# A change to a kernel

A Trainium2 kernel in Tile for eight cores. Each change is traced through the code before it is run; then its result is given, and at the end why.

## The inputs

From the reference program:

~~~python
kernel_name = 'mk_decoder_preln_d1_seqx_r4_855813'
~~~

The reference program's inputs, by name, type and shape, before any split over the cores:

~~~text
x: bfloat16 [8, 112, 512]
ctx_512: bfloat16 [8, 375, 128]
L0_attn_Wq: bfloat16 [512, 512]
L0_attn_bq: bfloat16 [512]
L0_attn_Wk: bfloat16 [512, 512]
L0_attn_bk: bfloat16 [512]
L0_attn_Wv: bfloat16 [512, 512]
L0_attn_bv: bfloat16 [512]
L0_attn_Wo: bfloat16 [512, 512]
L0_attn_bo: bfloat16 [512]
L0_xattn_Wq: bfloat16 [512, 512]
L0_xattn_Wkv_expand: bfloat16 [1024, 128]
L0_xattn_Wout: bfloat16 [512, 512]
L0_ffn_w_gating: bfloat16 [2, 512, 2048]
L0_ffn_w_linear: bfloat16 [2048, 512]
~~~

## The kernel

This version passes the check below.

~~~python
import numpy as np
import ml_dtypes
from concourse import mybir
from concourse.libnrt import PhysicalAddress, get_dma_mask_from_physical, logical_to_physical_core_id
from concourse.kernels.custom_comms.operand import DstId, remote_transfer
A = mybir.AluOpType
F = mybir.ActivationFunctionType
BF = mybir.dt.bfloat16
F32 = mybir.dt.float32
F16 = mybir.dt.float16
I16 = mybir.dt.int16
ET = mybir.EngineType
T = 112
E = 512
SC = 1.0 / float(np.sqrt(32.0))
ALL = ("core_a", "core_b", "hbm")
def input_shard_spec():
    return {
        "x": (ALL, None, None),
        "ctx_512": (ALL, None, None),
        "L0_xattn_Wq": (("core_a", "core_b"), "hbm"),
        "L0_xattn_Wout": (("core_a", "core_b"), "hbm"),
        "L0_xattn_Wkv_expand": (ALL, None),
        "L0_ffn_w_gating": (None, None, ALL),
        "L0_ffn_w_linear": (ALL, None),
    }
def _consts():
    p = np.arange(128)
    bf = ml_dtypes.bfloat16
    eye = np.eye(128, dtype=np.float32)
    perm = np.zeros((128, 128), np.float16)
    perm[p, p ^ 1] = 1.0
    pos = np.arange(T, dtype=np.float32)[None, :]
    theta = np.power(np.float32(10000.0), -(((p % 32) // 2) * 2).astype(np.float32) / 32)[:, None]
    cos = np.cos(pos * theta).astype(np.float16)
    sin = (np.sin(pos * theta) * np.where(p % 2 == 0, 1.0, -1.0)[:, None]).astype(np.float16)
    q = p[:, None]
    k = np.arange(T)[None, :]
    m = np.where(k > q, -1e30, 0.0).astype(bf)
    mt = np.where(q > k, 0.0, 2.0).astype(np.float16)
    a = np.concatenate([eye.astype(np.float16).view(np.int16), eye.astype(bf).view(np.int16)], axis=1)
    b = np.concatenate([x.view(np.int16) for x in (perm, cos, sin)], axis=1)
    d = np.concatenate([x.view(np.int16) for x in ((-eye).astype(bf), m, mt)], axis=1)
    return [np.ascontiguousarray(t) for t in (a, b, d, eye)]
def kernel(tc, ins, outs):
    nc = tc.nc
    V, S, P, PE, SY = nc.vector, nc.scalar, nc.gpsimd, nc.tensor, nc.sync
    out = outs[0]
    tabs = _consts()
    ca_d, cb_d, cd_d, ce_d = [nc.inline_tensor(t, name=f"ctab_{i}") for i, t in enumerate(tabs)]
    with tc.sbuf_pool(name="sb", bufs=1) as sb, tc.psum_pool(name="ps", bufs=1) as psp:
        def bank(i, shape, dt=F32):
            return psp.tile(shape, dt, tag=f"b{i}", name=f"b{i}", bufs=1)
        xin = sb.tile([T, E], BF, name="xin")
        ca = sb.tile([128, tabs[0].shape[1]], I16, name="ca")
        cbt = sb.tile([128, tabs[1].shape[1]], I16, name="cbt")
        cdt = sb.tile([128, tabs[2].shape[1]], I16, name="cdt")
        i32 = sb.tile([128, 128], F32, name="i32")
        wq = sb.tile([128, 4, E], BF, name="wq")
        wk = sb.tile([128, 4, E], BF, name="wk")
        wv = [sb.tile([128, 2, E], BF, name=f"wv{i}") for i in range(2)]
        wo = sb.tile([128, 4, E], BF, name="wo")
        brow = [sb.tile([128, E], BF, name=f"brow{i}") for i in range(2)]
        sel = sb.tile([128, 2, T], F16, name="sel")
        ctx = sb.tile([T, 128], BF, name="ctx")
        xw_in = sb.tile([128, 5, 128], BF, name="xw_in")
        xw_raw = sb.tile([128, 5, 128], BF, name="xw_raw")
        g_raw = sb.tile([128, 2, 4, 256], BF, name="g_raw")
        l_raw = sb.tile([128, 2, E], BF, name="l_raw")
        g_q = [sb.tile([128, 2, 4, 128], BF, name=f"g_q{h}") for h in range(2)]
        l_q = [sb.tile([128, E], BF, name=f"l_q{h}") for h in range(2)]
        xw = sb.tile([128, 8, 5, 128], BF, name="xw")
        gw = [sb.tile([128, 8, 2, 4, 128], BF, name=f"gw{h}") for h in range(2)]
        lw = [sb.tile([128, 8, E], BF, name=f"lw{h}") for h in range(2)]
        fin = [sb.tile([T, 8, 256], BF, name=f"fin{i}") for i in range(2)]
        fo = [sb.tile([T, 256], BF, name=f"fo{i}") for i in range(2)]
        wz = sb.tile([128, E], F16, name="wz")
        mhalf = sb.tile([128, 1], F32, name="mhalf")
        eps = sb.tile([128, 1], F32, name="eps")
        scr = sb.tile([1, 1], F32, name="scr")
        v1 = sb.tile([T, 16, 33], F16, name="v1")
        v2 = sb.tile([T, 16, 33], F16, name="v2")
        ident, identb = ca[:, 0:128].bitcast(F16), ca[:, 128:256].bitcast(BF)
        perm = cbt[:, 0:128].bitcast(F16)
        cos, sin = cbt[:, 128:240].bitcast(F16), cbt[:, 240:352].bitcast(F16)
        negi = cdt[:, 0:128].bitcast(BF)
        mask, cap = cdt[:, 128:240].bitcast(BF), cdt[:, 240:352].bitcast(F16)
        xr = []
        hs = [slice(0, 256), slice(256, 512)]
        def warm(b, n, cols=E):
            t = bank(b, [128, E])
            for _ in range(n):
                PE.matmul(t[:, 0:cols], lhsT=wz[:, 0:128], rhs=wz[:, 0:cols], start=True, stop=True)
        def fillx(n):
            for i in range(n):
                PE.matmul(xr[i % 2][:], lhsT=wz[:, 0:T], rhs=wz[:, 0:256], start=False, stop=False, skip_group_check=True)
        def ln_stats(srcs, on_act, mid=None):
            n = len(srcs)
            st = sb.tile([T, n, V.BN_STATS_DIM], F32, name="st", bufs=3)
            mv = sb.tile([T, 2], F32, name="mv", bufs=3)
            ve = sb.tile([T, 1], F32, name="ve", bufs=3)
            rstd = sb.tile([T, 1], F32, name="rstd", bufs=3)
            for i, x in enumerate(srcs):
                V.bn_stats(out=st[:, i], in_=x)
            V.bn_aggr(out=mv[:], in_=st[:])
            if on_act:
                S.activation(out=ve[:], in_=mv[:, 1:2], func=F.Sqrt, bias=eps[0:T], scale=1.0)
                if mid is not None:
                    mid(mv[:, 0:1])
                V.reciprocal(out=rstd[:], in_=ve[:])
            else:
                V.tensor_scalar(out=ve[:], in0=mv[:, 1:2], scalar1=1e-5, scalar2=None, op0=A.add)
                P.tensor_tensor(out=rstd[:], in0=ve[:], in1=mhalf[0:T], op=A.pow)
            return mv[:, 0:1], rstd[:, 0:1]
        def center(xr, mean, name):
            xc = [sb.tile([T, 256], F16, name=f"{name}{i}") for i in range(2)]
            V.tensor_scalar(out=xc[0][:], in0=xr[0][:], scalar1=mean, scalar2=None, op0=A.subtract)
            S.activation(out=xc[1][:], in_=xr[1][:], func=F.Identity, bias=mean, scale=-1.0)
            return xc
        def transpose_signed(xc, dst, b0, b1):
            for i, b in enumerate((b0, b1)):
                tp = bank(b, [128, 2, T])
                for c in range(2):
                    PE.matmul(tp[:, c, :], lhsT=xc[i][:, c * 128:(c + 1) * 128], rhs=(identb, negi)[i][0:T, 0:T], start=True, stop=True)
                if isinstance(dst, list):
                    (S.copy if i == 0 else V.tensor_copy)(out=dst[i][:], in_=tp[:])
                else:
                    (V.tensor_copy if i == 0 else S.copy)(out=dst[:, 2 * i:2 * i + 2, :], in_=tp[:])
        def row_bcast(rstd, b):
            rb = bank(b, [128, T])
            PE.matmul(rb[:], lhsT=rstd.to_broadcast([T, 128]), rhs=i32[0:T, 0:T], start=True, stop=True)
            rbs = sb.tile([128, T], F32, name="rbs")
            S.copy(out=rbs[:], in_=rb[:])
            return rbs
        def transpose4(src, dst, b0, b1):
            for i, b in enumerate((b0, b1)):
                tp = bank(b, [128, 2, T], F16)
                for c in range(2):
                    cc_ = 2 * i + c
                    PE.transpose(tp[:, c, :], src[:, cc_ * 128:(cc_ + 1) * 128], ident[0:T, 0:T])
                (V.tensor_copy if i == 0 else S.copy)(out=dst[:, 2 * i:2 * i + 2, :], in_=tp[:])
        def qa(src, t1):
            V.tensor_scalar(out=t1.bitcast(I16), in0=src.bitcast(I16), scalar1=0x7F80, scalar2=0x0040, op0=A.bitwise_and, op1=A.bitwise_or)
            V.tensor_scalar(out=t1, in0=t1, scalar1=1.5 * 2 ** -6, scalar2=16.0, op0=A.max, op1=A.mult)
        def open_bank(b, m):
            t = bank(b, [T, 4, T])
            PE.matmul(t[:], lhsT=identb[0:T, 0:T], rhs=m[0:T].unsqueeze(1).to_broadcast([T, 4, T]), start=True, stop=False)
            return t
        def attend(sg, qt, kt, vt, pfx, tb, pb, ob, hooks):
            nm = sb.tile([T, 16], BF, name="nm" + pfx)
            pt = sb.tile([T, 4, 4, T], F16, name="pt" + pfx)
            o = sb.tile([T, 4, 4, 32], F16, name="o" + pfx)
            tg = [None] * 4
            po = [None] * 2
            def mm_s(js):
                for c in range(4):
                    for j in js:
                        PE.matmul(sg[j][:, c, :], lhsT=qt[32 * j:32 * j + 32, c, :], rhs=kt[32 * j:32 * j + 32, c, :], start=False, stop=(c == 3))
            def mm_t(js):
                for j in js:
                    tg[j] = bank(tb[j], [T, 4, T])
                for c in range(4):
                    for j in js:
                        PE.matmul(tg[j][:, c, :], lhsT=kt[32 * j:32 * j + 32, c, :], rhs=qt[32 * j:32 * j + 32, c, :], start=(c == 0), stop=False, skip_group_check=True)
            def maxes(js):
                for j in js:
                    V.tensor_reduce(out=nm[:, 4 * j:4 * j + 4], in_=sg[j][:], axis=mybir.AxisListType.X, op=A.max)
            def close_t(j):
                for c in range(4):
                    i = 4 * j + c
                    PE.matmul(tg[j][:, c, :], lhsT=nm[:, i:i + 1].to_broadcast([T, T]), rhs=negi[0:T, 0:T], start=False, stop=(c == 3), skip_group_check=True)
                S.activation(out=pt[:, j], in_=tg[j][:], func=F.Exp, scale=SC)
            def causal(eng, j):
                eng.tensor_tensor(out=pt[:, j], in0=pt[:, j], in1=cap[0:T].unsqueeze(1).to_broadcast([T, 4, T]), op=A.min)
            def pv(j):
                for c in range(4):
                    PE.matmul(po[j // 2][:, j % 2, c, :], lhsT=pt[:, j, c, :], rhs=vt[:, 4 * c + j, :], start=True, stop=True)
            rec = [sb.tile([T, 2, 4], F32, name=f"rec{pfx}{i}") for i in range(2)]
            def recip(half):
                V.reciprocal(out=rec[half][:], in_=po[half][:, :, :, 32])
            def norm(half):
                V.tensor_tensor(out=o[:, :, 2 * half:2 * half + 2, :].rearrange("p c j d -> p j c d"), in0=po[half][:, :, :, 0:32], in1=rec[half][:].unsqueeze(3).to_broadcast([T, 2, 4, 32]), op=A.mult)
            hooks[0](mm_s, mm_t, close_t, maxes)
            for j in range(4):
                causal(V, j)
                if j == 3:
                    recip(0)
                if j % 2 == 0:
                    po[j // 2] = bank(pb[j // 2], [T, 2, 4, 33])
                pv(j)
                if j % 2 == 1:
                    hooks[1 + j // 2]()
            norm(0)
            recip(1)
            norm(1)
            hooks[3]()
            ot = sb.tile([128, 4, T], F16, name="ot" + pfx)
            transpose4(o[:].rearrange("p a b c -> p (a b c)"), ot, ob[0], ob[1])
            hooks[4]()
            return ot
        def w4(k):
            return ins[k][:, :].rearrange("(c p) e -> p c e", p=128)
        V.memset(wz[:], 0.0)
        V.memset(brow[0][:], 0.0)
        V.memset(mhalf[:], -0.5)
        V.memset(eps[:], 1e-5)
        V.memset(brow[1][:], 0.0)
        P.memset(sel[:], 0.0)
        for i in range(2):
            P.memset(sel[32 * i:32 * i + 1, i, :], 1.0)
        V.memset(v1[:, :, 32:33], 1.0)
        V.memset(v2[:, :, 32:33], 1.0)
        P.memset(fin[0][:], 0.0)
        V.memset(fin[1][:], 0.0)
        def bias_load(eng, i):
            eng.dma_start(out=brow[i // 2][32 * (i % 2):32 * (i % 2) + 1, :], in_=ins["L0_attn_" + ("bq", "bk", "bv", "bo")[i]][None, :])
        SY.dma_start(out=xin[:], in_=ins["x"][0])
        SY.dma_start(out=wq[:], in_=w4("L0_attn_Wq"))
        bias_load(S, 0)
        SY.dma_start(out=ca[:], in_=ca_d[:, :])
        bias_load(S, 1)
        S.activation(out=scr[:], in_=eps[0:1], func=F.Sqrt)
        SY.dma_start(out=wk[:], in_=w4("L0_attn_Wk"))
        SY.dma_start(out=cbt[:], in_=cb_d[:, :])
        SY.dma_start(out=xw_raw[:, 0:2, :], in_=ins["L0_xattn_Wq"][:, :].rearrange("o (c i) -> o c i", c=2))
        SY.dma_start(out=xw_raw[:, 2:4, :], in_=ins["L0_xattn_Wout"][:, :].rearrange("o (c i) -> o c i", c=2))
        SY.dma_start(out=xw_raw[:, 4, :], in_=ins["L0_xattn_Wkv_expand"][:, :])
        SY.dma_start(out=wv[0][:], in_=w4("L0_attn_Wv")[:, 0:2])
        SY.dma_start(out=cdt[:], in_=cd_d[:, :])
        bias_load(SY, 2)
        SY.dma_start(out=wv[1][:], in_=w4("L0_attn_Wv")[:, 2:4])
        G = ins["L0_ffn_w_gating"]
        for i in range(2):
            SY.dma_start(out=g_raw[:, i], in_=G[i].rearrange("(c p) h -> p c h", p=128))
        bias_load(SY, 3)
        SY.dma_start(out=wo[:], in_=w4("L0_attn_Wo"))
        SY.dma_start(out=ctx[:], in_=ins["ctx_512"][0, 0:T, :])
        with tc.collective(replica_groups=[list(range(8))], shared_outs=[xw[:], gw[0][:], gw[1][:], lw[0][:], lw[1][:], fin[0][:], fin[1][:]], sems=7) as cc, \
                tc.manual_schedule(engines={ET.PE, ET.DVE, ET.Activation, ET.Pool}):
            rs = cc.sems
            t1s = {}
            def piece(k):
                if k[0] == "g":
                    _, h, i = k
                    return g_raw[:, i, :, h * 128:(h + 1) * 128], g_q[h][:, i]
                h = k[1]
                return l_raw[:, h].rearrange("p (a b) -> p a b", a=4), l_q[h][:].rearrange("p (a b) -> p a b", a=4)
            def wqa(*k):
                t1s[k] = sb.tile([128, 4, 128], BF, name="wq1", bufs=6)
                qa(piece(k)[0], t1s[k][:])
            def wqb(eng, *k):
                t2 = sb.tile([128, 4, 128], BF, name="wq2", bufs=4)
                src, dst = piece(k)
                eng.tensor_tensor(out=t2[:], in0=t1s[k][:], in1=src, op=A.add)
                eng.tensor_tensor(out=dst, in0=t2[:], in1=t1s[k][:], op=A.subtract)
            def send_g(h):
                cc.remote_dma_broadcast_einops(gw[h][:], g_q[h][:], remote_sem=rs[1 + h], repeat="R p a b c -> S p R a b c")
            def send_l(h):
                cc.remote_dma_broadcast_einops(lw[h][:], l_q[h][:], remote_sem=rs[3 + h], repeat="R p a -> S p R a")
            warm(5, 8)
            mean, rstd = ln_stats([xin[:]], True)
            S.activation(out=scr[:], in_=mhalf[0:1], func=F.Exp)
            xn = sb.tile([T, E], F16, name="xn1")
            V.tensor_scalar(out=xn[:], in0=xin[:], scalar1=mean, scalar2=rstd, op0=A.subtract, op1=A.mult)
            xt = sb.tile([128, 4, T], F16, name="xt1")
            transpose4(xn, xt, 0, 1)
            pqk = []
            for w, bi, bk in ((wq, 0, (2, 3)), (wk, 1, (5, 0))):
                for i in range(2):
                    pq = bank(bk[i], [128, 2, T])
                    for mm in range(2):
                        m = 2 * i + mm
                        PE.matmul(pq[:, mm, :], lhsT=brow[0][:, m * 128:(m + 1) * 128], rhs=sel[:, bi, :], start=True, stop=False)
                        for c in range(4):
                            PE.matmul(pq[:, mm, :], lhsT=w[:, c, m * 128:(m + 1) * 128], rhs=xt[:, c, :], start=False, stop=(c == 3))
                    pqk.append(pq)
            cosb, sinb = [t.unsqueeze(1).to_broadcast([128, 2, T]) for t in (cos, sin)]
            qs, m1, m2 = [[sb.tile([128, 2, T], F16, name=f"{nm}{i}") for i in range(4)] for nm in ("qs", "m1_", "m2_")]
            qr = [sb.tile([128, 4, T], F16, name=f"qr{i}") for i in range(2)]
            for i in range(4):
                S.copy(out=qs[i][:], in_=pqk[i][:])
                V.tensor_tensor(out=m2[i][:], in0=qs[i][:], in1=sinb, op=A.mult)
                V.tensor_tensor(out=m1[i][:], in0=qs[i][:], in1=cosb, op=A.mult)
            tw = bank(4, [128, 5, 128], BF)
            for i in range(5):
                PE.transpose(tw[:, i, :], xw_raw[:, i, :], identb)
            S.copy(out=xw_in[:], in_=tw[:])
            def rope(dst, i):
                PE.matmul(dst, lhsT=perm, rhs=m2[i][:], start=True, stop=False)
                PE.matmul(dst, lhsT=ident, rhs=m1[i][:], start=False, stop=True)
            prq = bank(1, [128, 4, T])
            for i in range(2):
                rope(prq[:, 2 * i:2 * i + 2], i)
            S.copy(out=qr[0][:], in_=prq[:])
            sg = [open_bank(b, mask) for b in (2, 3)]
            prk = [bank(b, [128, 2, T]) for b in ("A", "B")]
            for i in range(2):
                rope(prk[i][:], 2 + i)
            V.tensor_copy(out=qr[1][:, 0:2], in_=prk[0][:])
            S.copy(out=qr[1][:, 2:4], in_=prk[1][:])
            sg += [open_bank(b, mask) for b in (5, 0)]
            pvv = [None]
            def vmm(c):
                if c == 0:
                    pvv[0] = bank("B", [T, E])
                PE.matmul(pvv[0][:], lhsT=xt[:, c, :], rhs=wv[c // 2][:, c % 2, :], start=(c == 0), stop=(c == 3))
            S.dma_start(out=l_raw[:], in_=ins["L0_ffn_w_linear"][:, :].rearrange("(h p) e -> p h e", p=128))
            S.dma_start(out=i32[:], in_=ce_d[:, :])
            cc.remote_dma_broadcast_einops(xw[:], xw_in[:], remote_sem=rs[0], repeat="R p a b -> S p R a b")
            bvc = sb.tile([128, 4], BF, name="bvc")
            def h0(mm_s, mm_t, close_t, maxes):
                mm_s(range(4))
                mm_t([0, 1, 2])
                maxes(range(4))
                vmm(0)
                vmm(1)
                close_t(0)
                vmm(2)
                vmm(3)
                S.copy(out=v1[:, :, 0:32], in_=pvv[0][:].rearrange("p (a b) -> p a b", a=16))
                close_t(1)
                mm_t([3])
                close_t(2)
                close_t(3)
                bvp = bank(0, [128, 4])
                for c in range(4):
                    PE.matmul(bvp[:, c:c + 1], lhsT=brow[1][:, c * 128:(c + 1) * 128], rhs=sel[:, 0, 0:1], start=True, stop=True)
                S.copy(out=bvc[:], in_=bvp[:])
                xr.extend([bank("A", [T, 256]), bank("B", [T, 256])])
                for i in range(2):
                    PE.matmul(xr[i][:], lhsT=identb[0:T, 0:T], rhs=xin[:, hs[i]], start=True, stop=False, skip_group_check=True)
                    PE.matmul(xr[i][:], lhsT=sel[:, 1, :], rhs=brow[1][:, hs[i]], start=False, stop=False, skip_group_check=True)
            def bvo(i, cs):
                for c in cs:
                    PE.matmul(xr[i][:], lhsT=bvc[:, c:c + 1].to_broadcast([128, T]), rhs=wo[:, c, hs[i]], start=False, stop=False, skip_group_check=True)
            def h1():
                bvo(0, (0, 1))
            def h2():
                bvo(0, (2, 3))
                bvo(1, (0, 1, 2, 3))
            def h4():
                fillx(2)
                wqa("g", 0, 0)
                wqb(P, "g", 0, 0)
                wqa("g", 0, 1)
            no = lambda: None
            ot = attend(sg, qr[0], qr[1], v1, "a", (1, "A", 4, 2), (3, 5), (1, 4), (h0, h1, h2, no, h4))
            for i in range(2):
                for c in range(4):
                    PE.matmul(xr[i][:], lhsT=ot[:, c, :], rhs=wo[:, c, hs[i]], start=False, stop=(c == 3), skip_group_check=True)
            mean, rstd = ln_stats([xr[0][:], xr[1][:]], False)
            tcx = bank(0, [128, T], BF)
            PE.transpose(tcx[:], ctx[:], identb[0:T, 0:T])
            ctxt = sb.tile([128, T], BF, name="ctxt")
            S.copy(out=ctxt[:], in_=tcx[:])
            sg = [open_bank(b, mask) for b in (1, 2)]
            cc.wait_inc(rs[0], 16, acquire=[xw[:]])
            pk = bank(0, [128, 4, T])
            for m in range(4):
                PE.matmul(pk[:, m, :], lhsT=xw[:, m, 4, :], rhs=ctxt[:], start=True, stop=True)
            pv2 = bank(5, [T, 4, 128])
            PE.matmul(pv2[:], lhsT=ctxt[:], rhs=xw[:, 4:8, 4, :], start=True, stop=True)
            warm(3, 1)
            xc = center(xr, mean, "xc2")
            wqa("l", 0)
            k2 = sb.tile([128, 4, T], F16, name="k2")
            S.copy(out=k2[:], in_=pk[:])
            S.copy(out=v2[:, :, 0:32], in_=pv2[:].rearrange("p a (b c) -> p (a b) c", b=4))
            xt2 = sb.tile([128, 4, T], F16, name="xt2")
            transpose_signed(xc, xt2, 3, 4)
            sg.append(open_bank(5, mask))
            wqb(P, "g", 0, 1)
            send_g(0)
            for i in range(2):
                wqa("g", 1, i)
                wqb(P, "g", 1, i)
            send_g(1)
            wqb(P, "l", 0)
            send_l(0)
            q2 = sb.tile([128, 4, T], F16, name="q2")
            for i in range(2):
                pq = bank(3 + i, [128, 2, T])
                for mm in range(2):
                    m = 2 * i + mm
                    for c in range(4):
                        PE.matmul(pq[:, mm, :], lhsT=xw[:, 2 * m + c // 2, c % 2, :], rhs=xt2[:, c, :], start=(c == 0), stop=(c == 3))
                if i == 0:
                    rbs = row_bcast(rstd, 0)
                V.tensor_tensor(out=q2[:, 2 * i:2 * i + 2], in0=pq[:], in1=rbs[:].unsqueeze(1).to_broadcast([128, 2, T]), op=A.mult)
            sg.append(open_bank(0, mask))
            def g0(mm_s, mm_t, close_t, maxes):
                mm_s(range(4))
                mm_t([0, 1])
                maxes(range(4))
                fillx(4)
                close_t(0)
                fillx(1)
                close_t(1)
                mm_t([2, 3])
                close_t(2)
                close_t(3)
                fillx(4)
            def g1():
                fillx(3)
            def g2():
                fillx(5)
            def g3():
                wqa("l", 1)
                wqb(P, "l", 1)
                send_l(1)
            def g4():
                fillx(2)
            ot2 = attend(sg, q2, k2, v2, "b", (3, 4, 1, 2), (0, 5), (3, 4), (g0, g1, g2, g3, g4))
            S.activation(out=scr[:], in_=eps[0:1], func=F.Sqrt)
            xwo = xw[:].rearrange("p (m two) a b -> p m two a b", two=2)
            for i in range(2):
                for c in range(4):
                    PE.matmul(xr[i][:].rearrange("p (a b) -> p a b", a=2), lhsT=ot2[:, c, :], rhs=xwo[:, 2 * i:2 * i + 2, c // 2, 2 + c % 2, :], start=False, stop=(c == 3), skip_group_check=True)
            c3 = []
            mean, rstd = ln_stats([xr[0][:], xr[1][:]], True, lambda m: c3.append(center(xr, m, 'xc3')))
            warm(2, 7)
            xc = c3[0]
            u1 = [sb.tile([T, 256], F16, name=f"u1{i}") for i in range(2)]
            u2 = [sb.tile([T, 256], F16, name=f"u2{i}") for i in range(2)]
            xq = [sb.tile([T, 256], F16, name=f"xq{i}") for i in range(2)]
            V.tensor_scalar(out=xc[0][:], in0=xc[0][:], scalar1=rstd, scalar2=None, op0=A.mult)
            S.activation(out=xc[1][:], in_=xc[1][:], func=F.Copy, scale=rstd)
            S.activation(out=scr[:], in_=mhalf[0:1], func=F.Gelu_apprx_tanh)
            for i in range(2):
                V.tensor_scalar(out=u1[i][:].bitcast(I16), in0=xc[i][:].bitcast(I16), scalar1=0x7C00, scalar2=None, op0=A.bitwise_and)
            for i in range(2):
                V.tensor_scalar(out=u1[i][:], in0=u1[i][:], scalar1=2.0 ** -6, scalar2=1.5 * 2 ** 7, op0=A.max, op1=A.mult)
            for i in range(2):
                V.tensor_tensor(out=u2[i][:], in0=u1[i][:], in1=xc[i][:], op=A.add)
            for i in range(2):
                V.tensor_tensor(out=xq[i][:], in0=u2[i][:], in1=u1[i][:], op=A.subtract)
            warm(3, 4)
            xt3 = [sb.tile([128, 2, T], F16, name=f"xt3{i}") for i in range(2)]
            transpose_signed(xq, xt3, 0, 1)
            for h in range(2):
                cc.wait_inc(rs[1 + h], 16, acquire=[gw[h][:]])
            for h in range(2):
                cc.wait_inc(rs[3 + h], 16, acquire=[lw[h][:]])
            grp = [(0, 0, 4), (0, 4, 4), (1, 0, 3), (1, 3, 3), (1, 6, 2)]
            gb = [(2, 3), (4, 5), (0, 1), (2, 3), (4, 5)]
            aqs = []
            def lin(n, i):
                h, a0, na = grp[n]
                for a in range(na):
                    PE.matmul(xr[i][:], lhsT=aqs[n][:, a, :], rhs=lw[h][:, a0 + a, hs[i]], start=False, stop=(n == 4 and a == na - 1), skip_group_check=True)
            acts = []
            def gate(n):
                h, a0, na = grp[n]
                pg, pf = [bank(b, [128, na, T]) for b in gb[n]]
                for i, pp in ((0, pg), (1, pf)):
                    if n == 0 and i == 0:
                        for cp in range(2):
                            for a in range(na):
                                for c in (2 * cp, 2 * cp + 1):
                                    PE.matmul(pp[:, a, :], lhsT=gw[h][:, a0 + a, i, c, :], rhs=xt3[cp][:, c % 2, :], start=(a == 0 and c == 0), stop=(c == 3), skip_group_check=True)
                        continue
                    for a in range(na):
                        for c in range(4):
                            PE.matmul(pp[:, a, :], lhsT=gw[h][:, a0 + a, i, c, :], rhs=xt3[c // 2][:, c % 2, :], start=(c == 0), stop=(c == 3))
                gl, ac, t1, t2 = [sb.tile([128, na, T], BF, name=f"{nm}{na}", bufs=2) for nm in ("gl", "ac", "fa", "fb")]
                aq = sb.tile([128, na, T], BF, name=f"aq{n}")
                S.activation(out=gl[:], in_=pg[:], func=F.Gelu_apprx_tanh)
                acts.append((pf, gl, ac, t1, t2))
                aqs.append(aq)
            def act_mul(n):
                ff, gl, ac, t1, t2 = acts[n]
                V.tensor_tensor(out=ac[:], in0=ff[:], in1=gl[:], op=A.mult)
            def act_and(n):
                ff, gl, ac, t1, t2 = acts[n]
                V.tensor_scalar(out=t1[:].bitcast(I16), in0=ac[:].bitcast(I16), scalar1=0x7F80, scalar2=0x0040, op0=A.bitwise_and, op1=A.bitwise_or)
            def act_max(n):
                t1 = acts[n][3]
                V.tensor_scalar(out=t1[:], in0=t1[:], scalar1=1.5 * 2 ** -6, scalar2=16.0, op0=A.max, op1=A.mult)
            def act_add(n):
                ff, gl, ac, t1, t2 = acts[n]
                V.tensor_tensor(out=t2[:], in0=t1[:], in1=ac[:], op=A.add)
            def act_sub(eng, n):
                ff, gl, ac, t1, t2 = acts[n]
                eng.tensor_tensor(out=aqs[n][:], in0=t2[:], in1=t1[:], op=A.subtract)
            for n in range(2):
                gate(n)
                act_mul(n)
                act_and(n)
                act_max(n)
                act_add(n)
                act_sub(P, n)
            gate(2)
            gate(3)
            gate(4)
            act_mul(2)
            act_and(2)
            act_max(2)
            act_mul(3)
            act_add(2)
            act_sub(P, 2)
            act_and(3)
            act_max(3)
            act_mul(4)
            act_add(3)
            act_and(4)
            act_sub(V, 3)
            act_max(4)
            act_add(4)
            act_sub(V, 4)
            for n in range(4):
                lin(n, 0)
            lin(0, 1)
            lin(4, 0)
            V.tensor_copy(out=fo[0][:], in_=xr[0][:])
            for n in (1, 2, 3, 4):
                lin(n, 1)
            S.copy(out=fo[1][:], in_=xr[1][:])
            for arm in tc.SwitchCoreId([ET.Pool], n=256):
                rank = arm.logical % 8
                me = arm.pa.phys
                node = [logical_to_physical_core_id(lg, arm.node_id_4, trn_type="TRN2") for lg in range(128)]
                first = arm.logical % 128 - rank
                dst = node[first]
                pa = PhysicalAddress.from_phys(dst)
                total = sum(bin(get_dma_mask_from_physical(node[first + r], dst)).count("1") for r in range(8))
                for i in range(2):
                    cc.remote_dma_fused([remote_transfer(
                        dst_ids=[DstId(rid=pa.rid, pnc=pa.pnc)], dma_engine_mask=get_dma_mask_from_physical(me, dst),
                        remote_sem=rs[5 + i].sem, src=fo[i][:], dst=fin[i][:, rank, :])])
                if rank == 0:
                    for i in range(2):
                        cc.wait_inc(rs[5 + i], total, acquire=[fin[i][:]])
        for i in range(2):
            (SY, S)[i].dma_start(out=out[:, :, hs[i]].rearrange("b t e -> t b e"), in_=fin[i][:])
~~~

## The check

Each version is built for the chip and then run in the instruction-level simulator with its race detector on. The run must end, and the outputs must be finite and agree with the reference within bounds. A version can fail by a data race, a semaphore race, a deadlock, NaN or inf, wrong values, a read of memory that it has not written, or a refusal by the build. The simulator fills memory that was never written with NaN and refuses most reads of bytes that still belong to an earlier tile. Tile gives a tile its slot at its first write; tiles of one tag take their slots in the order in which the code first writes them, while other ready work may be reordered; a deadlock over slots is found when the kernel is built.

## Change 1, to the kernel above

~~~diff
--- before.py
+++ after.py
@@ -37,7 +37,7 @@
     q = p[:, None]
     k = np.arange(T)[None, :]
     m = np.where(k > q, -1e30, 0.0).astype(bf)
-    mt = np.where(q > k, 0.0, 2.0).astype(np.float16)
+    mt = np.where(q > k, -1e30, 0.0).astype(bf)
     a = np.concatenate([eye.astype(np.float16).view(np.int16), eye.astype(bf).view(np.int16)], axis=1)
     b = np.concatenate([x.view(np.int16) for x in (perm, cos, sin)], axis=1)
     d = np.concatenate([x.view(np.int16) for x in ((-eye).astype(bf), m, mt)], axis=1)
@@ -78,13 +78,14 @@
         mhalf = sb.tile([128, 1], F32, name="mhalf")
         eps = sb.tile([128, 1], F32, name="eps")
         scr = sb.tile([1, 1], F32, name="scr")
-        v1 = sb.tile([T, 16, 33], F16, name="v1")
-        v2 = sb.tile([T, 16, 33], F16, name="v2")
+        v1 = sb.tile([T, E], F16, name="v1")
+        v2 = sb.tile([T, E], F16, name="v2")
+        ones = sb.tile([T, 32], F16, name="ones")
         ident, identb = ca[:, 0:128].bitcast(F16), ca[:, 128:256].bitcast(BF)
         perm = cbt[:, 0:128].bitcast(F16)
         cos, sin = cbt[:, 128:240].bitcast(F16), cbt[:, 240:352].bitcast(F16)
         negi = cdt[:, 0:128].bitcast(BF)
-        mask, cap = cdt[:, 128:240].bitcast(BF), cdt[:, 240:352].bitcast(F16)
+        mask, mask_t = cdt[:, 128:240].bitcast(BF), cdt[:, 240:352].bitcast(BF)
         xr = []
         hs = [slice(0, 256), slice(256, 512)]
         def warm(b, n, cols=E):
@@ -146,58 +147,47 @@
             t = bank(b, [T, 4, T])
             PE.matmul(t[:], lhsT=identb[0:T, 0:T], rhs=m[0:T].unsqueeze(1).to_broadcast([T, 4, T]), start=True, stop=False)
             return t
-        def attend(sg, qt, kt, vt, pfx, tb, pb, ob, hooks):
-            nm = sb.tile([T, 16], BF, name="nm" + pfx)
-            pt = sb.tile([T, 4, 4, T], F16, name="pt" + pfx)
-            o = sb.tile([T, 4, 4, 32], F16, name="o" + pfx)
-            tg = [None] * 4
-            po = [None] * 2
-            def mm_s(js):
-                for c in range(4):
+        def heads(ap, m):
+            return ap.rearrange("p (j m d) -> p m j d", j=4, m=4)[:, m]
+        class Attend:
+            def __init__(self, sg, qt, kt, vt, pfx, tb, pb):
+                self.sg, self.qt, self.kt, self.vt, self.tb, self.pb, self.pfx = sg, qt, kt, vt, tb, pb, pfx
+                self.nm = sb.tile([T, 16], BF, name="nm" + pfx)
+                self.pt = sb.tile([T, 4, 4, T], F16, name="pt" + pfx)
+                self.ot = sb.tile([128, 4, T], F16, name="ot" + pfx)
+                self.tg = [None] * 4
+                self.po = [None] * 4
+            def mm_s(self):
+                for m in range(4):
+                    for j in range(4):
+                        r = slice(32 * j, 32 * j + 32)
+                        PE.matmul(self.sg[j][:, m, :], lhsT=self.qt[r, m, :], rhs=self.kt[r, m, :], start=False, stop=(m == 3))
+            def open_t(self, js):
+                for j in js:
+                    self.tg[j] = open_bank(self.tb[j], mask_t)
+            def mm_t(self, js):
+                for m in range(4):
                     for j in js:
-                        PE.matmul(sg[j][:, c, :], lhsT=qt[32 * j:32 * j + 32, c, :], rhs=kt[32 * j:32 * j + 32, c, :], start=False, stop=(c == 3))
-            def mm_t(js):
-                for j in js:
-                    tg[j] = bank(tb[j], [T, 4, T])
-                for c in range(4):
-                    for j in js:
-                        PE.matmul(tg[j][:, c, :], lhsT=kt[32 * j:32 * j + 32, c, :], rhs=qt[32 * j:32 * j + 32, c, :], start=(c == 0), stop=False, skip_group_check=True)
-            def maxes(js):
-                for j in js:
-                    V.tensor_reduce(out=nm[:, 4 * j:4 * j + 4], in_=sg[j][:], axis=mybir.AxisListType.X, op=A.max)
-            def close_t(j):
-                for c in range(4):
-                    i = 4 * j + c
-                    PE.matmul(tg[j][:, c, :], lhsT=nm[:, i:i + 1].to_broadcast([T, T]), rhs=negi[0:T, 0:T], start=False, stop=(c == 3), skip_group_check=True)
-                S.activation(out=pt[:, j], in_=tg[j][:], func=F.Exp, scale=SC)
-            def causal(eng, j):
-                eng.tensor_tensor(out=pt[:, j], in0=pt[:, j], in1=cap[0:T].unsqueeze(1).to_broadcast([T, 4, T]), op=A.min)
-            def pv(j):
-                for c in range(4):
-                    PE.matmul(po[j // 2][:, j % 2, c, :], lhsT=pt[:, j, c, :], rhs=vt[:, 4 * c + j, :], start=True, stop=True)
-            rec = [sb.tile([T, 2, 4], F32, name=f"rec{pfx}{i}") for i in range(2)]
-            def recip(half):
-                V.reciprocal(out=rec[half][:], in_=po[half][:, :, :, 32])
-            def norm(half):
-                V.tensor_tensor(out=o[:, :, 2 * half:2 * half + 2, :].rearrange("p c j d -> p j c d"), in0=po[half][:, :, :, 0:32], in1=rec[half][:].unsqueeze(3).to_broadcast([T, 2, 4, 32]), op=A.mult)
-            hooks[0](mm_s, mm_t, close_t, maxes)
-            for j in range(4):
-                causal(V, j)
-                if j == 3:
-                    recip(0)
-                if j % 2 == 0:
-                    po[j // 2] = bank(pb[j // 2], [T, 2, 4, 33])
-                pv(j)
-                if j % 2 == 1:
-                    hooks[1 + j // 2]()
-            norm(0)
-            recip(1)
-            norm(1)
-            hooks[3]()
-            ot = sb.tile([128, 4, T], F16, name="ot" + pfx)
-            transpose4(o[:].rearrange("p a b c -> p (a b c)"), ot, ob[0], ob[1])
-            hooks[4]()
-            return ot
+                        r = slice(32 * j, 32 * j + 32)
+                        PE.matmul(self.tg[j][:, m, :], lhsT=self.kt[r, m, :], rhs=self.qt[r, m, :], start=False, stop=False, skip_group_check=True)
+            def maxes(self):
+                for j in range(4):
+                    V.tensor_reduce(out=self.nm[:, 4 * j:4 * j + 4], in_=self.sg[j][:], axis=mybir.AxisListType.X, op=A.max)
+            def close_t(self, j):
+                for m in range(4):
+                    i = 4 * j + m
+                    PE.matmul(self.tg[j][:, m, :], lhsT=self.nm[:, i:i + 1].to_broadcast([T, T]), rhs=negi[0:T, 0:T], start=False, stop=(m == 3), skip_group_check=True)
+                S.activation(out=self.pt[:, j], in_=self.tg[j][:], func=F.Exp, scale=SC)
+            def pv(self, j):
+                po = bank(self.pb[j], [128, 2, T])
+                for s in range(2):
+                    for m in range(4):
+                        h = 4 * j + m
+                        w = self.vt[:, 32 * h:32 * h + 32] if s == 0 else ones[:]
+                        PE.matmul(po[32 * m:32 * m + 32, s, :], lhsT=w, rhs=self.pt[:, j, m, :], start=True, stop=True)
+                rec = sb.tile([128, T], F32, name=f"rec{self.pfx}{j}")
+                V.reciprocal(out=rec[:], in_=po[:, 1, :])
+                V.tensor_tensor(out=self.ot[:, j, :], in0=po[:, 0, :], in1=rec[:], op=A.mult)
         def w4(k):
             return ins[k][:, :].rearrange("(c p) e -> p c e", p=128)
         V.memset(wz[:], 0.0)
@@ -208,8 +198,7 @@
         P.memset(sel[:], 0.0)
         for i in range(2):
             P.memset(sel[32 * i:32 * i + 1, i, :], 1.0)
-        V.memset(v1[:, :, 32:33], 1.0)
-        V.memset(v2[:, :, 32:33], 1.0)
+        V.memset(ones[:], 1.0)
         P.memset(fin[0][:], 0.0)
         V.memset(fin[1][:], 0.0)
         def bias_load(eng, i):
@@ -248,11 +237,15 @@
             def wqa(*k):
                 t1s[k] = sb.tile([128, 4, 128], BF, name="wq1", bufs=6)
                 qa(piece(k)[0], t1s[k][:])
+            t2s = {}
+            def wq_add(eng, *k):
+                t2s[k] = sb.tile([128, 4, 128], BF, name="wq2", bufs=4)
+                eng.tensor_tensor(out=t2s[k][:], in0=t1s[k][:], in1=piece(k)[0], op=A.add)
+            def wq_sub(eng, *k):
+                eng.tensor_tensor(out=piece(k)[1], in0=t2s[k][:], in1=t1s[k][:], op=A.subtract)
             def wqb(eng, *k):
-                t2 = sb.tile([128, 4, 128], BF, name="wq2", bufs=4)
-                src, dst = piece(k)
-                eng.tensor_tensor(out=t2[:], in0=t1s[k][:], in1=src, op=A.add)
-                eng.tensor_tensor(out=dst, in0=t2[:], in1=t1s[k][:], op=A.subtract)
+                wq_add(eng, *k)
+                wq_sub(eng, *k)
             def send_g(h):
                 cc.remote_dma_broadcast_einops(gw[h][:], g_q[h][:], remote_sem=rs[1 + h], repeat="R p a b c -> S p R a b c")
             def send_l(h):
@@ -270,9 +263,9 @@
                     pq = bank(bk[i], [128, 2, T])
                     for mm in range(2):
                         m = 2 * i + mm
-                        PE.matmul(pq[:, mm, :], lhsT=brow[0][:, m * 128:(m + 1) * 128], rhs=sel[:, bi, :], start=True, stop=False)
+                        PE.matmul(pq[:, mm, :], lhsT=heads(brow[0][:], m), rhs=sel[:, bi, :], start=True, stop=False)
                         for c in range(4):
-                            PE.matmul(pq[:, mm, :], lhsT=w[:, c, m * 128:(m + 1) * 128], rhs=xt[:, c, :], start=False, stop=(c == 3))
+                            PE.matmul(pq[:, mm, :], lhsT=heads(w[:, c], m), rhs=xt[:, c, :], start=False, stop=(c == 3))
                     pqk.append(pq)
             cosb, sinb = [t.unsqueeze(1).to_broadcast([128, 2, T]) for t in (cos, sin)]
             qs, m1, m2 = [[sb.tile([128, 2, T], F16, name=f"{nm}{i}") for i in range(4)] for nm in ("qs", "m1_", "m2_")]
@@ -292,63 +285,48 @@
             for i in range(2):
                 rope(prq[:, 2 * i:2 * i + 2], i)
             S.copy(out=qr[0][:], in_=prq[:])
-            sg = [open_bank(b, mask) for b in (2, 3)]
-            prk = [bank(b, [128, 2, T]) for b in ("A", "B")]
+            sg = [open_bank(b, mask) for b in ("A", "B")]
+            prk = [bank(b, [128, 2, T]) for b in (2, 3)]
             for i in range(2):
                 rope(prk[i][:], 2 + i)
             V.tensor_copy(out=qr[1][:, 0:2], in_=prk[0][:])
             S.copy(out=qr[1][:, 2:4], in_=prk[1][:])
             sg += [open_bank(b, mask) for b in (5, 0)]
-            pvv = [None]
-            def vmm(c):
-                if c == 0:
-                    pvv[0] = bank("B", [T, E])
-                PE.matmul(pvv[0][:], lhsT=xt[:, c, :], rhs=wv[c // 2][:, c % 2, :], start=(c == 0), stop=(c == 3))
+            at = Attend(sg, qr[0], qr[1], v1, "a", (1, 2, 3, 4), (1, 2, 5, 0))
+            at.open_t([0])
+            pvv = bank(4, [T, E])
+            for c in range(4):
+                PE.matmul(pvv[:], lhsT=xt[:, c, :], rhs=wv[c // 2][:, c % 2, :], start=(c == 0), stop=False)
+            PE.matmul(pvv[:], lhsT=sel[:, 0, :], rhs=brow[1][:], start=False, stop=True)
+            S.copy(out=v1[:], in_=pvv[:])
             S.dma_start(out=l_raw[:], in_=ins["L0_ffn_w_linear"][:, :].rearrange("(h p) e -> p h e", p=128))
             S.dma_start(out=i32[:], in_=ce_d[:, :])
             cc.remote_dma_broadcast_einops(xw[:], xw_in[:], remote_sem=rs[0], repeat="R p a b -> S p R a b")
-            bvc = sb.tile([128, 4], BF, name="bvc")
-            def h0(mm_s, mm_t, close_t, maxes):
-                mm_s(range(4))
-                mm_t([0, 1, 2])
-                maxes(range(4))
-                vmm(0)
-                vmm(1)
-                close_t(0)
-                vmm(2)
-                vmm(3)
-                S.copy(out=v1[:, :, 0:32], in_=pvv[0][:].rearrange("p (a b) -> p a b", a=16))
-                close_t(1)
-                mm_t([3])
-                close_t(2)
-                close_t(3)
-                bvp = bank(0, [128, 4])
-                for c in range(4):
-                    PE.matmul(bvp[:, c:c + 1], lhsT=brow[1][:, c * 128:(c + 1) * 128], rhs=sel[:, 0, 0:1], start=True, stop=True)
-                S.copy(out=bvc[:], in_=bvp[:])
-                xr.extend([bank("A", [T, 256]), bank("B", [T, 256])])
+            at.mm_s()
+            at.open_t([1, 2])
+            at.mm_t([0, 1, 2])
+            at.maxes()
+            at.open_t([3])
+            at.mm_t([3])
+            for k in (("g", 0, 0), ("g", 0, 1)):
+                wqa(*k)
+            at.close_t(0)
+            wqb(P, "g", 0, 0)
+            wq_add(P, "g", 0, 1)
+            for i, b in enumerate(("A", "B")):
+                at.close_t(i + 1)
+                xr.append(bank(b, [T, 256]))
+                PE.matmul(xr[i][:], lhsT=identb[0:T, 0:T], rhs=xin[:, hs[i]], start=True, stop=False, skip_group_check=True)
+                PE.matmul(xr[i][:], lhsT=sel[:, 1, :], rhs=brow[1][:, hs[i]], start=False, stop=False, skip_group_check=True)
+            at.close_t(3)
+            for j in range(4):
+                at.pv(j)
+            for j in range(4):
                 for i in range(2):
-                    PE.matmul(xr[i][:], lhsT=identb[0:T, 0:T], rhs=xin[:, hs[i]], start=True, stop=False, skip_group_check=True)
-                    PE.matmul(xr[i][:], lhsT=sel[:, 1, :], rhs=brow[1][:, hs[i]], start=False, stop=False, skip_group_check=True)
-            def bvo(i, cs):
-                for c in cs:
-                    PE.matmul(xr[i][:], lhsT=bvc[:, c:c + 1].to_broadcast([128, T]), rhs=wo[:, c, hs[i]], start=False, stop=False, skip_group_check=True)
-            def h1():
-                bvo(0, (0, 1))
-            def h2():
-                bvo(0, (2, 3))
-                bvo(1, (0, 1, 2, 3))
-            def h4():
-                fillx(2)
-                wqa("g", 0, 0)
-                wqb(P, "g", 0, 0)
-                wqa("g", 0, 1)
-            no = lambda: None
-            ot = attend(sg, qr[0], qr[1], v1, "a", (1, "A", 4, 2), (3, 5), (1, 4), (h0, h1, h2, no, h4))
-            for i in range(2):
-                for c in range(4):
-                    PE.matmul(xr[i][:], lhsT=ot[:, c, :], rhs=wo[:, c, hs[i]], start=False, stop=(c == 3), skip_group_check=True)
+                    PE.matmul(xr[i][:], lhsT=at.ot[:, j, :], rhs=wo[:, j, hs[i]], start=False, stop=(j == 3), skip_group_check=True)
             mean, rstd = ln_stats([xr[0][:], xr[1][:]], False)
+            wq_sub(P, "g", 0, 1)
+            send_g(0)
             tcx = bank(0, [128, T], BF)
             PE.transpose(tcx[:], ctx[:], identb[0:T, 0:T])
             ctxt = sb.tile([128, T], BF, name="ctxt")
@@ -357,65 +335,58 @@
             cc.wait_inc(rs[0], 16, acquire=[xw[:]])
             pk = bank(0, [128, 4, T])
             for m in range(4):
-                PE.matmul(pk[:, m, :], lhsT=xw[:, m, 4, :], rhs=ctxt[:], start=True, stop=True)
+                PE.matmul(pk[:, m, :], lhsT=xw[:, 0:4, 4, 32 * m:32 * m + 32], rhs=ctxt[:], start=True, stop=True)
             pv2 = bank(5, [T, 4, 128])
             PE.matmul(pv2[:], lhsT=ctxt[:], rhs=xw[:, 4:8, 4, :], start=True, stop=True)
             warm(3, 1)
             xc = center(xr, mean, "xc2")
-            wqa("l", 0)
             k2 = sb.tile([128, 4, T], F16, name="k2")
             S.copy(out=k2[:], in_=pk[:])
-            S.copy(out=v2[:, :, 0:32], in_=pv2[:].rearrange("p a (b c) -> p (a b) c", b=4))
+            S.copy(out=v2[:], in_=pv2[:].rearrange("p a b -> p (a b)"))
             xt2 = sb.tile([128, 4, T], F16, name="xt2")
             transpose_signed(xc, xt2, 3, 4)
             sg.append(open_bank(5, mask))
-            wqb(P, "g", 0, 1)
-            send_g(0)
             for i in range(2):
                 wqa("g", 1, i)
                 wqb(P, "g", 1, i)
             send_g(1)
-            wqb(P, "l", 0)
-            send_l(0)
+            xwq = xw[:].rearrange("p (m two) a b -> p two a m b", two=2)
             q2 = sb.tile([128, 4, T], F16, name="q2")
             for i in range(2):
                 pq = bank(3 + i, [128, 2, T])
                 for mm in range(2):
                     m = 2 * i + mm
                     for c in range(4):
-                        PE.matmul(pq[:, mm, :], lhsT=xw[:, 2 * m + c // 2, c % 2, :], rhs=xt2[:, c, :], start=(c == 0), stop=(c == 3))
+                        PE.matmul(pq[:, mm, :], lhsT=xwq[:, c // 2, c % 2, :, 32 * m:32 * m + 32], rhs=xt2[:, c, :], start=(c == 0), stop=(c == 3))
                 if i == 0:
                     rbs = row_bcast(rstd, 0)
                 V.tensor_tensor(out=q2[:, 2 * i:2 * i + 2], in0=pq[:], in1=rbs[:].unsqueeze(1).to_broadcast([128, 2, T]), op=A.mult)
             sg.append(open_bank(0, mask))
-            def g0(mm_s, mm_t, close_t, maxes):
-                mm_s(range(4))
-                mm_t([0, 1])
-                maxes(range(4))
-                fillx(4)
-                close_t(0)
-                fillx(1)
-                close_t(1)
-                mm_t([2, 3])
-                close_t(2)
-                close_t(3)
-                fillx(4)
-            def g1():
-                fillx(3)
-            def g2():
-                fillx(5)
-            def g3():
-                wqa("l", 1)
-                wqb(P, "l", 1)
-                send_l(1)
-            def g4():
-                fillx(2)
-            ot2 = attend(sg, q2, k2, v2, "b", (3, 4, 1, 2), (0, 5), (3, 4), (g0, g1, g2, g3, g4))
+            at = Attend(sg, q2, k2, v2, "b", (3, 4, 1, 2), (3, 4, 5, 0))
+            at.mm_s()
+            at.open_t([0, 1])
+            at.mm_t([0, 1])
+            at.maxes()
+            for k in range(2):
+                wqa("l", k)
+            fillx(2)
+            at.close_t(0)
+            for k in range(2):
+                wqb(P, "l", k)
+                send_l(k)
+            at.open_t([2])
+            at.close_t(1)
+            at.open_t([3])
+            at.mm_t([2, 3])
+            at.close_t(2)
+            at.close_t(3)
+            for j in range(4):
+                at.pv(j)
             S.activation(out=scr[:], in_=eps[0:1], func=F.Sqrt)
             xwo = xw[:].rearrange("p (m two) a b -> p m two a b", two=2)
-            for i in range(2):
-                for c in range(4):
-                    PE.matmul(xr[i][:].rearrange("p (a b) -> p a b", a=2), lhsT=ot2[:, c, :], rhs=xwo[:, 2 * i:2 * i + 2, c // 2, 2 + c % 2, :], start=False, stop=(c == 3), skip_group_check=True)
+            for j in range(4):
+                for i in range(2):
+                    PE.matmul(xr[i][:].rearrange("p (a b) -> p a b", a=2), lhsT=at.ot[:, j, :], rhs=xwo[:, 2 * i:2 * i + 2, j // 2, 2 + j % 2, :], start=False, stop=(j == 3), skip_group_check=True)
             c3 = []
             mean, rstd = ln_stats([xr[0][:], xr[1][:]], True, lambda m: c3.append(center(xr, m, 'xc3')))
             warm(2, 7)
~~~

### Trace

1. Hunks in order.
 - `mt` becomes a bf16 additive mask, -1e30 where `q > k`.
 - `v1`, `v2` become `[T, E]`; new `ones` `[T, 32]`; `cap` becomes `mask_t`.
 - `attend` becomes class `Attend`, plus `heads`. Output is computed already transposed in `pv`, into `[128, 2, T]` banks; the `rec` tiles change shape.
 - The `v1`/`v2` ones columns go; `ones` gets a memset.
 - `wqb` is split into `wq_add` and `wq_sub`, tag `wq2`, bufs 4.
 - Projections take `heads(...)` as lhsT.
 - First attention: `sg` in A, B, 5, 0; `prk` in 2, 3; `pvv` in 4 with the bv bias; `bvo` goes; `send_g(0)` moves forward.
 - Second attention: `pk` and `q2` weights regrouped; `xwq` new; `l` sends moved; tb (3,4,1,2), pb (3,4,5,0).

2. Mask table. `tg` has keys on partitions and queries along the free axis. `mt` uses `q` for the partition and `k` for the column, so -1e30 falls where key > query, which is causal. `cdt` width stays 128+112+112 = 352 int16, so `cdt[:, 240:352].bitcast(BF)` is exactly `mt`. The diagonal is never masked, so `maxes` gives finite values. A masked entry reaches exp at about -1.8e29, which gives 0, and a query's sum includes its diagonal term. Could a NaN arise? -1e30 plus a finite score stays finite, and each partition of `tg` receives all three contributions. No.

3. Head order in self-attention. `heads(ap, m)` splits 512 columns as (j=4, m=4, d=32) and picks m, so chunk m, rows 32j..32j+31, hold head 4j+m. First trip m=0: heads 0, 4, 8, 12. Last trip m=3: heads 3, 7, 11, 15. The bias uses the same view of `brow[0]`. RoPE tables depend on `p % 32`, and `perm` swaps p with p^1, so the permutation of whole heads leaves them valid. `mm_s` and `mm_t` use the same rows r and chunk m for q and k. In `pv`, `h = 4 * j + m` reads `vt[:, 32h:32h+32]` and `pt[:, j, m, :]`: head 4j+m on both sides. Consistent.

4. Shape of that lhsT. It is `[128, 4, 32]`, a partition step plus two free steps, 128 columns in all. The Trainium skill (SBUF) says an operand is a start address with step/count pairs of a 4-D layout, dim 0 giving the partitions; later dims here step 128 elements within the row. For `xw` the step is 5*128 = 640 for `pk` and 1280 for `xwq`, below 32768. FWL's stated limit is the column step, here 1 inside a run of 32; each of its four 32-column chunks is one run. The text does not show what the builder says of a 3-D lhsT; the operand fits the encoding.

5. `pv` output. `PE.matmul(po[32 * m:32 * m + 32, s, :], ...)`: K = 112 from partition 0, M = 32, N = 112, output starting at partition 0, 32, 64, 96. These are column tiles, legal at those starts. All four share one bank; the PSUM page states different column tiles may write the same bank at once in disjoint partitions, and only row tiles conflict. The row position is 0 for all four.

6. Does `start=True` for s=1 damage s=0? It clears bits in that bank and quadrant, not data, and nothing accumulates onto s=0 afterwards. m=0..3 by s=0..1 covers all 128 partitions and 2*112 columns (896 bytes of 2048). `ones[:]` makes each of 32 rows the sum over keys, so `po[:, 1, :]` is the denominator for exactly the head in those rows. `V.memset(ones[:], 1.0)` writes it. The reciprocal has one PSUM input; the multiply takes `po` from PSUM and `rec` from SBUF, one PSUM tensor each. Closed.

7. Output order. `ot[:, j, :]` partition 32m+d is feature 32(4j+m)+d = 128j + p, the row order of `wo[:, j, ...]`. `xwo[:, 2i:2i+2, j // 2, 2 + j % 2, :]` likewise indexes input chunk j. Right for both attentions.

8. Bias of V. `sel[:, 0, :]` is one on partition 0 only; `brow[1]` row 0 is bv, row 32 bo, the rest zero. The matmul adds bv to every token, stop=True on the last of five. Normalised weights sum to 1, so dropping `bvo` is balanced. No double bias: `bvo` and its `bvc` both left.

9. Cross-attention weights. Rank is 2*block+two; `xw[:, r, 4, :]` holds K features 128r.. for r<4. `xw[:, 0:4, 4, 32m:32m+32]` gives head 4j+m at j=r. `xwq[:, c // 2, c % 2, :, 32m:32m+32]` picks ranks 2j + c//2, output feature 128j+32m+d, input chunk c. Both agree with step 3. `v2` is the flat order of ranks 4..7, head h at 32h. `xw` is read after `cc.wait_inc(rs[0], 16, acquire=[xw[:]])`. Closed.

10. Banks, first attention: can a first write precede the old tile's last reader in engine order? A, B fresh for `sg`; 2, 3 held `pq`, copied to `qs` before `prk`; 5, 0 likewise; 1 held `prq`, copied before `open_t([0])`; 4 held `tw`, copied to `xw_in` before `pvv`. `open_t([1, 2])` reuses 2, 3 after `prk` copies; `open_t([3])` takes 4 after `S.copy(out=v1[:], ...)`. `xr` takes A and B after `maxes`. `pv` 0..3 take 1, 2 (after exps of tg 0, 1) and 5, 0 (after `maxes`). No reader comes later than its successor's writer.

11. Second attention. `tcx` in 0 follows po 3's multiply; `sg` in 1, 2 follow po 0, 1; `pk` follows the `ctxt` copy; `pv2` in 5 follows po 2; `warm(3, 1)` follows exp of tg 2; bank 4's transpose follows exp of tg 3. `open_t([0, 1])` in 3, 4 follows the `q2` multiplies; `open_t([2])`, `open_t([3])` in 1, 2 follow `maxes`, and `mm_t([2, 3])` follows both openings. `pv` takes 3, 4 after exps 0, 1, then 5, 0 after `maxes`. Later `warm(2, 7)`, `warm(3, 4)` and 0, 1 follow all readers. No cycle.

12. Accumulation in `tg` and `xr`. `open_t` starts the whole `[T, 4, T]` region, so each `mm_t` and `close_t` adds. Row tiles j go to different banks within each call of `mm_s` or `mm_t`, so no two row tiles of one call share a bank. `fillx(2)` adds zero from `wz` to `xr`.

13. Slots and sends. `wq1`: six tiles, six slots. `wq2`: six tiles on Pool, four slots; order g00 add/sub, g01 add, g01 sub, g10, g11, l0, l1; the fifth needs g00, whose sub is already issued. `send_g(0)` follows both `wq_sub` for h=0, each `l` send follows its `wqb`. Each send keeps its own `rs` entry, with waits of 16 unchanged; nothing local writes `gw` or `lw`. Moving g0 ahead of the `rs[0]` wait makes no core wait for more, since the `xw` send comes earlier still. `g_raw` and `l_raw` loads are issued before their `wqa`. Closed.

14. Weighing. Head permutation, banks, slots and sends all close. The riskiest new access is `po[32 * m:32 * m + 32, s, :]` with four column tiles in one bank, closed by disjoint quadrants and by complete start/stop writes. The residual doubt is the builder's treatment of the 3-D lhsT. The forecast is a pass.

Verdict before the run: it passes the check (chance of passing: 83 in 100).

### Result

The version was refused by the build.

~~~text
AssertionError: matmul: the stationary operand (lhsT) lowers to [[512, 128], [128, 4], [1, 32]], which must be a [K, M] pattern with exactly one free dimension (got 3 dims including the partition dim); slice or rearrange lhsT so its free dims merge (the compiler back end: "RHS AP can only have one free dimension")
~~~

## Trying a fix

The message prints the lhsT as [[512, 128], [128, 4], [1, 32]]: partition step 512, then two free dims. `brow[0]` has rows of 512 elements, `wq` rows of 2048, so the refused operand is `heads(brow[0][:], m)`, the first projection matmul. `heads`, added by the change, takes 32 columns from each of four blocks 128 apart, which cannot merge into one free dim. Step 4 left this question open. The same slip stands in `heads(w[:, c], m)`, in the `pk` weights (steps 640 and 1) and in `xwq` (1280 and 1). A repair that leaves `Attend` and `wo` as they are must keep head 4j+m at rows 32j of chunk m, with weights whose free dims merge. Writing each 32-column block to its own 32 output partitions supplies that at all four places without a permuted weight copy.

~~~diff
--- before.py
+++ after.py
@@ -148,6 +148,4 @@
             PE.matmul(t[:], lhsT=identb[0:T, 0:T], rhs=m[0:T].unsqueeze(1).to_broadcast([T, 4, T]), start=True, stop=False)
             return t
-        def heads(ap, m):
-            return ap.rearrange("p (j m d) -> p m j d", j=4, m=4)[:, m]
         class Attend:
             def __init__(self, sg, qt, kt, vt, pfx, tb, pb):
@@ -264,7 +262,10 @@
                     for mm in range(2):
                         m = 2 * i + mm
-                        PE.matmul(pq[:, mm, :], lhsT=heads(brow[0][:], m), rhs=sel[:, bi, :], start=True, stop=False)
-                        for c in range(4):
-                            PE.matmul(pq[:, mm, :], lhsT=heads(w[:, c], m), rhs=xt[:, c, :], start=False, stop=(c == 3))
+                        for j in range(4):
+                            r = slice(32 * j, 32 * j + 32)
+                            f = slice(128 * j + 32 * m, 128 * j + 32 * m + 32)
+                            PE.matmul(pq[r, mm, :], lhsT=brow[0][:, f], rhs=sel[:, bi, :], start=True, stop=False)
+                            for c in range(4):
+                                PE.matmul(pq[r, mm, :], lhsT=w[:, c, f], rhs=xt[:, c, :], start=False, stop=(c == 3))
                     pqk.append(pq)
             cosb, sinb = [t.unsqueeze(1).to_broadcast([128, 2, T]) for t in (cos, sin)]
@@ -336,5 +337,6 @@
             pk = bank(0, [128, 4, T])
             for m in range(4):
-                PE.matmul(pk[:, m, :], lhsT=xw[:, 0:4, 4, 32 * m:32 * m + 32], rhs=ctxt[:], start=True, stop=True)
+                for j in range(4):
+                    PE.matmul(pk[32 * j:32 * j + 32, m, :], lhsT=xw[:, j, 4, 32 * m:32 * m + 32], rhs=ctxt[:], start=True, stop=True)
             pv2 = bank(5, [T, 4, 128])
             PE.matmul(pv2[:], lhsT=ctxt[:], rhs=xw[:, 4:8, 4, :], start=True, stop=True)
@@ -351,5 +353,4 @@
                 wqb(P, "g", 1, i)
             send_g(1)
-            xwq = xw[:].rearrange("p (m two) a b -> p two a m b", two=2)
             q2 = sb.tile([128, 4, T], F16, name="q2")
             for i in range(2):
@@ -357,6 +358,7 @@
                 for mm in range(2):
                     m = 2 * i + mm
-                    for c in range(4):
-                        PE.matmul(pq[:, mm, :], lhsT=xwq[:, c // 2, c % 2, :, 32 * m:32 * m + 32], rhs=xt2[:, c, :], start=(c == 0), stop=(c == 3))
+                    for j in range(4):
+                        for c in range(4):
+                            PE.matmul(pq[32 * j:32 * j + 32, mm, :], lhsT=xw[:, 2 * j + c // 2, c % 2, 32 * m:32 * m + 32], rhs=xt2[:, c, :], start=(c == 0), stop=(c == 3))
                 if i == 0:
                     rbs = row_bcast(rstd, 0)
~~~

Every patched lhsT is a run of 32 columns, so it has one free dim. The four blocks fill partitions 0 to 127, and each block finishes its sum before the next starts; a start clears only bits over finished sums. Outputs begin at 0, 32, 64 and 96, as `pv` already does. No tile or bank is added. The remaining risk is a second fault that the refusal hid, in the rewritten attention or its bank order. A pass is likely. Chance of passing: 82 in 100.

The patched version stopped with an error in the simulator.

~~~text
concourse.bass_interp.WorkerFailure: Worker process crashed during simulation: 1 (exit code 1), 2 (exit code 1), 3 (exit code 1), 4 (exit code 1), 5 (exit code 1), 6 (exit code 1), 7 (exit code 1), 8 (exit code 1)
Worker 1 raised RuntimeError: Attempt to read from psum tensor b1_425 but that data is in the middle of an accumulation group.
(The other workers' errors are in this exception's `raised`, and on stderr.)
~~~

### A second try, on top of the first

The first try's fault is gone: the build no longer refuses an lhsT, and the simulator now meets a fault it hid. The message names only `b1_425`; that it is a `tg` tile is likely. In bank 1 `prq` ends with stop=True and `po` starts and stops every matmul. `tg[0]` is opened by `open_bank`, without `skip_group_check`, but `mm_t` and `close_t` carry `skip_group_check=True`. The kernel that passed had that flag on the start in `mm_t` too. So the checked group opened by `open_t` is likely never closed by the unchecked stop at m == 3 before the Exp reads. `sg` uses the same opening, has no flag on its later matmuls, and reads well after its stop on slice 3. Removing both flags counts the whole group and covers all eight `tg` tiles, while flagging the opening would loosen the check.

~~~diff
--- before.py
+++ after.py
@@ -168,5 +168,5 @@
                     for j in js:
                         r = slice(32 * j, 32 * j + 32)
-                        PE.matmul(self.tg[j][:, m, :], lhsT=self.kt[r, m, :], rhs=self.qt[r, m, :], start=False, stop=False, skip_group_check=True)
+                        PE.matmul(self.tg[j][:, m, :], lhsT=self.kt[r, m, :], rhs=self.qt[r, m, :], start=False, stop=False)
             def maxes(self):
                 for j in range(4):
@@ -175,5 +175,5 @@
                 for m in range(4):
                     i = 4 * j + m
-                    PE.matmul(self.tg[j][:, m, :], lhsT=self.nm[:, i:i + 1].to_broadcast([T, T]), rhs=negi[0:T, 0:T], start=False, stop=(m == 3), skip_group_check=True)
+                    PE.matmul(self.tg[j][:, m, :], lhsT=self.nm[:, i:i + 1].to_broadcast([T, T]), rhs=negi[0:T, 0:T], start=False, stop=(m == 3))
                 S.activation(out=self.pt[:, j], in_=self.tg[j][:], func=F.Exp, scale=SC)
             def pv(self, j):
~~~

Each `tg` bank now has one checked start over its four slices, checked additions, and a checked stop before the Exp, the pattern that `sg` already passes with. The arithmetic is unchanged and nothing else writes the bank in between. The risks are that the simulator treats the flag differently from this reading, and that a later fault, in values or a remote send, is still hidden. A pass remains the likelier result. Chance of passing: 85 in 100.

The patched version passed the check.

The run confirms both repairs together, though not on a chip: 32-column weights build, and `tg` reads pass once both flags go. It tested neither flag removal alone, nor showed which `b1` tile was read. The patch cures the fault for the build and adds checking. It keeps the head regrouping but gives up 128-column weight operands: 60 projection matmuls become 240. No printed lhsT of the old form remains.

## Why change 1 failed

The rule comes from the build: in a matmul without a `perf_mode`, as all of these are, the free dims of a stationary operand must merge into one. A moving operand may keep several. Before the change, whole 128-column slices gave each projection lhsT one free dim.

The second fault lay in the group check, and its rule is inferred from the two runs: a group opened under the check has to be closed under it before it is read. Matmuls with `skip_group_check=True` did not close what `open_bank` had opened. Before the change `tg` carried the flag from its start to its stop, so no checked group was open, while `sg` went without it throughout. The new `open_t` mixed the two forms. Removing the flag alters neither the `start` and `stop` arguments nor the operands. The second patch therefore changes only how the simulator checks the group: the sums in `tg` were already opened and closed by the same `start` and `stop`, and no arithmetic was mended.

On a chip. The build refuses this version, so no program exists and nothing reaches a chip.

The trace in hindsight. Step 4 reached the right operand and closed it wrongly: "the operand fits the encoding". It took the general 4-D tensor layout of the SBUF page as permission for a stationary operand. It noted that the builder's view of a 3-D lhsT was unknown, yet step 14 carried that only as "residual doubt" and ranked the `po` output slice as the riskiest new access. That slice was never altered and passed in the last run.

The printed code gave a hint. In the first kernel every lhsT has one free dimension, while matmul inputs with two, such as `rhs=xw[:, 4:8, 4, :]` and the `mask` broadcast, are always moving. That contrast suggests a limit without proving it.

Step 12 followed the sums in `tg` and did not compare the flags: the opening lacked `skip_group_check`, and the closing matmuls had it. Steps 3 and 9 hold: the patched version keeps the head order that they derive.

To carry over. When a change gives a matmul's lhsT a new view, write the lowered pattern and check that its free dims merge into one; a moving operand with several free dims is no evidence for a stationary one. When it changes how an accumulation group is opened, continued or closed, compare `skip_group_check` on its start, its middle and its stop.
